# A change to a kernel

A Trainium2 kernel in raw Bass. Each change is traced through the code before it is run; then its result is given, and at the end why.

## The inputs

From the reference program:

~~~python
kernel_name = 'mk_conv_seq_d1_conv_nchw128_3d322e'
~~~

The reference program's inputs, by name, type and shape:

~~~text
x: float32 [32, 128, 56, 56]
L0_conv_w1: float32 [128, 128, 3, 3]
L0_conv_alpha1: float32 [1]
L0_conv_gamma1: float32 [128]
L0_conv_beta1: float32 [128]
L0_conv_w2: float32 [128, 128, 3, 3]
L0_conv_alpha2: float32 [1]
L0_conv_gamma2: float32 [128]
L0_conv_beta2: float32 [128]
~~~

## The kernel

This version passes the check below. Parts that the changes do not touch are left out, as marked.

~~~python
from contextlib import ExitStack
import concourse.bass as bass
import numpy as np
from concourse import mybir
F32 = mybir.dt.float32
F32R = mybir.dt.float32r
BF16 = mybir.dt.bfloat16
ALU = mybir.AluOpType
ACT = mybir.ActivationFunctionType
BN_EPS = 1e-5
Q_MIN, Q_MAX = -4.0, 3.0
ROUND = 12582912.0
SCALE = 24.0
SLOTS = 10
XBUFS = 7
ARENA_XBUFS = 6
KEPT = 4
HALVED = 2
def residual_block(nc, x, w1, alpha1, gamma1, beta1, w2, alpha2, gamma2, beta2, out):
    IMAGES, C, H, W = x.shape
    TAPS = w1.shape[2] * w1.shape[3]
    PIX = H * W
    GROUPS = 2
    G_TILES = 5
    TILES = GROUPS * G_TILES
    WINO = 4 * TILES
    N = TILES * W
    CHUNKS = [(40, 48), (48, 56)]
    NC = len(CHUNKS)
    PITCH = W + 1
    N_RUN = TILES * PITCH
    N_SIZE = (N_RUN + 7) // 8 * 8
    LEAD = 1
    M = 6
    PAIRS = M // 2
    QUAD = 4
    M_BANK = [[2, 4, 0, 6, 4, 2], [6, 4, 0, 2, 4, 6]]
    D_ROWS = H - WINO + 1
    D_PLANE = LEAD + D_ROWS * PITCH + 1
    P_PLANE = (LEAD + 2 * TILES * PITCH + 7) // 8 * 8
    D_SIZE = (D_PLANE + 7) // 8 * 8
    RELU_PARTS = [(WINO - 1, H), (0, WINO - 1)]
    NR = len(RELU_PARTS)
    SUMS = TAPS + 12
    WEIGHTS = TAPS + 15
    M_WEIGHT = [12, 15, 18, 21, 9, 6]
    NSQ = 3
    SUM_COLS = 4 + NC + 4
    COLS = SUM_COLS + NSQ
    SPILL = IMAGES - SLOTS
    STEPS = 2 * IMAGES
    AHEAD = 3
    PADS = 2 * (2 * PAIRS + 2) + 2
    LSQ_G = float(np.float32(1.0) / np.sqrt(np.float32(float(C * C * TAPS) * Q_MAX)))
# ... lines 55 to 57 left out
    y1_dram = nc.dram_tensor("conv1_spill", (SPILL, C, PIX), F32, kind="Internal").ap()
    y2_dram = nc.dram_tensor("conv2_spill", (SPILL, C, PIX), F32, kind="Internal").ap()
    with ExitStack() as ctx:
        def sb(name, shape, dt):
            return ctx.enter_context(nc.sbuf_tensor(name, shape, dt))
        def sem(name):
            return ctx.enter_context(nc.semaphore(name))
        slots = sb("slots", [C, SLOTS, W + PIX], F32)
        AT_W, AT_D = 0, PIX
        AT_QP = AT_D + 2 * D_SIZE + 2 * N_SIZE
        AT_V = AT_QP + 6 * N
        AT_P = AT_V + M * N
        TEMPS = AT_P + 2 * PAIRS * P_PLANE
        XBUF_AT = [AT_W, AT_QP + 6 * N - PIX, AT_V, AT_D, AT_P, TEMPS - PIX]
        size = TEMPS + 2 * N_SIZE
        assert WEIGHTS * C <= PIX and AT_D + PIX <= XBUF_AT[1] and 6 * N >= PIX
        assert AT_P + PIX <= AT_P + 3 * P_PLANE <= TEMPS - PIX
        base = (nc.sbuf_base + 31) // 32 * 32
        sb("plane_arena", [C, size], F32)
        def placed(name, n, dt, start):
            return nc.alloc_sbuf_tensor_at(name, [C, n], dt, offset=base + start * 4)
        w1T = nc.alloc_sbuf_tensor_at("w1T", [C, WEIGHTS, C], F32R, offset=base + AT_W * 4)
        w2_base = (nc.sbuf_base + 31) // 32 * 32
        sb("w2_arena", [C, PIX], F32)
        wT = [w1T, nc.alloc_sbuf_tensor_at("w2T", [C, WEIGHTS, C], F32R, offset=w2_base)]
        q_rows = placed("q_rows", 4 * N, F32, AT_QP)
        p_rows = placed("p_rows", 2 * N, F32, AT_QP + 4 * N)
        v_rows = placed("v_rows", M * N, F32, AT_V)
        v_plane = [[placed(f"v{k}_{part}", P_PLANE, F32R, AT_P + (2 * k + h) * P_PLANE) for k in range(PAIRS)]
                   for h, part in enumerate(("hi", "lo"))]
        d_plane = [placed(f"d_{part}", D_PLANE, F32R, AT_D + h * D_SIZE) for h, part in enumerate(("hi", "lo"))]
        m1, m3 = (placed(name, N_RUN, F32, AT_D + 2 * D_SIZE + k * N_SIZE) for k, name in enumerate(("m1", "m3")))
        d1, s1 = (placed(name, N_RUN, F32, TEMPS + k * N_SIZE) for k, name in enumerate(("d1", "s1")))
        xbuf = [placed(f"xbuf{b}", PIX, F32, XBUF_AT[b])[:, :] for b in range(ARENA_XBUFS)]
        xbuf.append(nc.alloc_sbuf_tensor_at("xbuf_w2", [C, PIX], F32, offset=w2_base)[:, :])
        ident = sb("ident", [C, C], BF16)
        alpha_in = sb("alpha_in", [C, 2], F32)
        gb = sb("gamma_beta", [C, 4], F32)
        alpha = sb("alpha_s", [C, 2], F32)
        alpha_squared = sb("alpha_squared", [C, 2], F32)
        tiny = sb("tiny", [C, 16], F32)
        minus_half = sb("minus_half", [C, 1], F32)
        affine = sb("affine", [C, 2, 2], F32)
        squares = sb("squares", [C, 2 * N], BF16)
        sums = [sb(f"sums{b}", [C, COLS], F32) for b in range(2)]
        totals = sb("totals", [C, 2, COLS], F32)
        minus_shift = sb("minus_shift", [C, 2], F32)
        psum = ctx.enter_context(nc.psum_tensor("conv_psum", [C, 8, 512], F32))
        w_raw = [slots[:, SLOTS - 1, W + k * C * TAPS:W + (k + 1) * C * TAPS] for k in range(2)]
        w_int = [slots[:, SLOTS - 2, W:W + C * SUMS // 2].bitcast(BF16),
                 nc.alloc_sbuf_tensor_at("w2_int", [C, SUMS * C], BF16,
                                         offset=w2_base + PIX * 4 - SUMS * C * 2)[:, :]]
        w_landed = [sem("w1_landed"), sem("w2_landed")]
        alpha_landed = sem("alpha_landed")
        small_landed = sem("small_landed")
        x0_top_landed = sem("x0_top_landed")
        x0_rest_landed = sem("x0_rest_landed")
        ident_zeroed = sem("ident_zeroed")
        ident_ready = sem("ident_ready")
        half_ready = sem("half_ready")
        pads_ready = sem("pads_ready")
        zeros_ready = sem("zeros_ready")
        dve_step = sem("dve_step")
        alpha_ready = sem("alpha_ready")
        w_int_ready = [sem("w1_int_ready"), sem("w2_int_ready")]
        transposed = sem("transposed")
        wT_ready = sem("wT_ready")
# ... lines 125 to 129 left out
        v_ready = sem("v_ready")
        hi_ready = [sem(f"hi{k}_ready") for k in range(PAIRS)]
        lo_ready = [sem(f"lo{k}_ready") for k in range(PAIRS)]
        direct_hi_ready = sem("direct_hi_ready")
        direct_lo_ready = sem("direct_lo_ready")
        relu_ready = sem("relu_ready")
        m_done = sem("m_done")
        outer_done = sem("outer_done")
        outer_rows_ready = sem("outer_rows_ready")
        m_copied = sem("m_copied")
        sums_ready = sem("sums_ready")
        rows_ready = sem("rows_ready")
        chunk_done = sem("chunk_done")
# ... lines 143 to 154 left out
        SR = 6
        RR = 4
        OR = 4
        OD = 2
        def slot(p, r0=0, r1=H):
            a, b = (r0 + 1) * W, (r1 + 1) * W
            if isinstance(p, int):
                return slots[:, p % SLOTS, a:b]
            return slots[:, bass.ds(p % SLOTS, 1), a:b].rearrange("c s n -> c (s n)")
        def every_fourth(p, r0):
            return slot(p, 0, WINO).rearrange("c (g r four w) -> c g r four w", g=GROUPS, four=4, w=W)[:, :, :, r0, :]
        def outer_two(p):
            rows = slot(p, 0, WINO).rearrange("c (r four w) -> c r four w", four=4, w=W)
            return rows[:, :, 0:4:3, :]
        def two_of_four(p, r0, first):
            rows = slot(p, r0, r0 + WINO).rearrange("c (r n) -> c r n", n=4 * W)
            return rows[:, :, first * W:(first + 2) * W]
        def dram_image(t, i):
            if isinstance(i, int):
                return t[i]
            return t[bass.ds(i, 1)].rearrange("b c n -> c (b n)")
        def rows_of(ap):
            return ap.rearrange("c (r w) -> c r w", w=W)
        def window(plane, r0, r1):
            at = LEAD + r0 * PITCH
            return plane[:, at:at + (r1 - r0) * PITCH].rearrange("c (r w) -> c r w", w=PITCH)[:, :, 0:W]
        def run_length(rows):
            return (rows * PITCH - 1 + 1) // 2 * 2
        def run(plane, r0, r1, shift):
            at = LEAD + r0 * PITCH + shift
            return plane[:, at:at + run_length(r1 - r0)]
        def bank_run(bank, rows):
            return psum[:, bank, 0:run_length(rows)]
        def bank_rows(bank, rows):
            at = bank * 512 - min(bank, 1)
            flat = psum.rearrange("c b n -> c (b n)")[:, at:at + rows * PITCH]
            col = min(bank, 1)
            return flat.rearrange("c (r w) -> c r w", w=PITCH)[:, :, col:col + W]
        def group_rows(bank):
            return psum[:, bank:bank + GROUPS, 0:G_TILES * PITCH].rearrange("c g (r w) -> c g r w", w=PITCH)[:, :, :, 0:W]
        G_RUN = run_length(G_TILES)
        def group_runs(bank):
            return psum[:, bank:bank + GROUPS, 0:G_RUN]
        def chunk_bank(b, j):
            return M_BANK[1 - b][0] + j
        def grouped(ap):
            return ap.rearrange("c (g n) -> c g n", g=GROUPS)[:, :, 0:G_RUN]
        def rows_in_group(ap, grp):
            return ap[:, grp * G_TILES * PITCH:(grp + 1) * G_TILES * PITCH].rearrange(
                "c (r w) -> c r w", w=PITCH)[:, :, 0:W]
        def pair_window(half, k):
            return window(v_plane[half][k], 0, 2 * TILES)
        def pair_rows(k):
            return rows_of(v_rows[:, 2 * k * N:2 * (k + 1) * N])
        W_LOTS = [[(0, 8), (8, 9), (9, 17), (17, SUMS)], [(0, 8), (8, 16), (16, SUMS)]]
        W_BANK = [[0, 1, 4, 5], [2, 3, 0]]
        EXPLICIT = 10
        TAKES = 6
        def w_bank(k, h):
            return psum[:, W_BANK[k][h], :].bitcast(BF16)
        def clip_taps(k):
            return nc.vector.tensor_scalar(w_raw[k], w_raw[k], tiny[:, 2 + k:3 + k], Q_MAX, ALU.mult, ALU.min)
        def round_taps(k):
            return nc.vector.tensor_scalar(w_raw[k], w_raw[k], Q_MIN, ROUND, ALU.max, ALU.add)
        def integer_taps(k):
            return nc.vector.tensor_scalar(w_int[k][:, 0:TAPS * C].rearrange("o (t c) -> o c t", t=TAPS),
                                           w_raw[k].rearrange("o (c t) -> o c t", t=TAPS),
                                           ROUND, None, ALU.subtract)
        SUM_OPS = 6
        def sum_taps(k, n):
            g0, g1, g2 = (w_int[k][:, kh * 3 * C:(kh + 1) * 3 * C] for kh in range(3))
            a, b, c, d = (w_int[k][:, (TAPS + 3 * j) * C:(TAPS + 3 * j + 3) * C] for j in range(4))
            out, in0, scalar, in1 = ((b, g2, 1.0, g0), (d, g2, 4.0, g0), (a, g1, 1.0, b), (b, g1, -1.0, b),
                                     (c, g1, 2.0, d), (d, g1, -2.0, d))[n]
            return nc.vector.scalar_tensor_tensor(out=out, in0=in0, scalar=scalar, in1=in1, op0=ALU.mult, op1=ALU.add)
        TURN = SLOTS - KEPT
        FINAL = ([(2 * SPILL + q, (2 * SPILL + q) % IMAGES, None) for q in range(TURN)]
                 + [(2 * SPILL + k % TURN, (SPILL + k) % IMAGES, k) for k in range(SPILL)]
                 + [(2 * SPILL + q, (2 * SPILL + q) % IMAGES, None) for q in range(TURN, SLOTS)])
        def parts_of(j):
            return [(0, H)] if j < IMAGES - HALVED else [(0, H // 2), (H // 2, H)]
        PARTS_BEFORE = [sum(len(parts_of(i)) for i in range(j)) for j in range(IMAGES + 1)]
        def stored(j):
            return out_stored[j % XBUFS], 16 * sum(len(parts_of(i)) for i in range(j % XBUFS, j + 1, XBUFS))
        block = ctx.enter_context(nc.Block())
        @block.sync
        def _(sp):
            def squared_through(g):
                sp.wait_ge(squared, g * NSQ + (NSQ + 1))
            for k, a in enumerate((alpha1, alpha2)):
                sp.dma_start(alpha_in[:, k:k + 1], a.rearrange("(a n) -> a n", a=1).to_broadcast([C, 1])
                             ).then_inc(alpha_landed, 16)
            sp.dma_start(w_raw[0], w1.rearrange("o c a b -> o (c a b)")).then_inc(w_landed[0], 16)
            top = (WINO - 1) * W
            sp.dma_start(slot(0, WINO - 1, H), xi[0, :, top:PIX]).then_inc(x0_rest_landed, 16)
            sp.dma_start(slot(0, 0, WINO - 1), xi[0, :, 0:top]).then_inc(x0_top_landed, 16)
            sp.dma_start(slot(1), xi[1]).then_inc(x_landed[1], 16)
            sp.dma_start(w_raw[1], w2.rearrange("o c a b -> o (c a b)")).then_inc(w_landed[1], 16)
            sp.dma_start(slot(2), xi[2]).then_inc(x_landed[0], 16)
            def phase1_load(m, b, old=None, lot=None):
                sp.wait_ge(qp_ready, (m - 2) * 2 + 2)
                if isinstance(m, int) and m == SLOTS - 2:
                    sp.wait_ge(wT_ready, TAKES)
                if isinstance(m, int) and m == SLOTS - 1:
                    sp.wait_ge(w_int_ready[1], 1)
                if old is not None:
                    squared_through(old)
                    sp.wait_ge(y1_stored[b], lot * 16 + 16)
                sp.dma_start(slot(m), dram_image(xi, m)).then_inc(x_landed[b], 16)
            def phase1_store(k, b, lot):
                squared_through(k)
                if not (isinstance(lot, int) and lot == 0):
                    sp.wait_ge(y1_stored[b], lot * 16)
                sp.dma_start(dram_image(y1_dram, k), slot(k)).then_inc(y1_stored[b], 16)
            FIRST = SLOTS - AHEAD
            for k in range(FIRST):
# ... lines 271 to 280 left out
            for b in range(2):
                sp.wait_ge(y1_stored[b], 16 * (SPILL // 2))
            def phase2_load(m, b, old, lot):
                sp.wait_ge(relu_ready, (m - 2) * NR + NR)
                squared_through(old + IMAGES)
                sp.wait_ge(y2_stored[b], lot * 16 + 16)
                sp.dma_start(slot(m + SPILL), dram_image(y1_dram, old)).then_inc(y1_landed[b], 16)
            def phase2_store(k, b, lot):
                squared_through(k + IMAGES)
                if not (isinstance(lot, int) and lot == 0):
                    sp.wait_ge(y2_stored[b], lot * 16)
                sp.dma_start(dram_image(y2_dram, k), slot(k + SPILL)).then_inc(y2_stored[b], 16)
            for k in range(FIRST):
                phase2_store(k, k % 2, k // 2)
# ... lines 295 to 302 left out
            def load_residual(j):
                sp.dma_start(xbuf[j % XBUFS], xi[FINAL[j][1]]).then_inc(res_landed[j % XBUFS], 16)
            def load_y2(j):
                sp.wait_ge(*stored(j - TURN))
                sp.dma_start(slot(FINAL[j][0]), y2_dram[FINAL[j][2]]).then_inc(y2_landed[j % XBUFS], 16)
            sp.wait_ge(m_done, IMAGES * QUAD + 1)
            load_residual(0)
            sp.wait_ge(v_ready, STEPS * PAIRS)
            load_residual(1)
            for k in range(PAIRS):
                sp.wait_ge(lo_ready[k], STEPS)
            load_residual(2)
            sp.wait_ge(chunk_done, STEPS * NC)
            sp.wait_ge(sums_ready, STEPS * SR - 2)
            load_residual(3)
            sp.wait_ge(m_done, STEPS * QUAD)
            load_residual(4)
            for b in range(2):
                sp.wait_ge(y2_stored[b], 16 * (SPILL // 2))
            sp.wait_ge(outer_done, STEPS * OD)
            load_residual(5)
            load_residual(6)
# ... lines 325 to 329 left out
                    load_y2(j + TURN)
            for j in range(IMAGES - XBUFS, IMAGES):
                sp.wait_ge(*stored(j))
        @block.gpsimd
        def _(pool):
            nc.gpsimd.memset(minus_half[:, :], -0.5).then_inc(half_ready, 1)
            nc.gpsimd.memset(ident[:, :], 0.0).then_inc(ident_zeroed, 1)
            pool.wait_ge(ident_zeroed, 1)
            nc.gpsimd.affine_select(out=ident[:, :], in_=ident[:, :], compare_op=ALU.not_equal, fill=1.0, base=0,
                                    pattern=[[-1, C]], channel_multiplier=1).then_inc(ident_ready, 1)
            for plane in (*v_plane[0], *v_plane[1], *d_plane):
                nc.gpsimd.memset(plane[:, 0:LEAD].bitcast(F32), 0.0).then_inc(pads_ready, 1)
                rows = (plane.shape[1] - LEAD) // PITCH
                nc.gpsimd.memset(plane[:, LEAD:LEAD + rows * PITCH].rearrange("c (r w) -> c r w", w=PITCH)
                                 [:, :, W:PITCH].bitcast(F32), 0.0).then_inc(pads_ready, 1)
            for plane in d_plane:
                nc.gpsimd.memset(plane[:, D_PLANE - 1:D_PLANE].bitcast(F32), 0.0).then_inc(pads_ready, 1)
            def lo_of_pair(g, k):
                pool.wait_ge(hi_ready[k], g + 1)
                nc.gpsimd.tensor_tensor(pair_window(1, k), pair_rows(k), pair_window(0, k).bitcast(F32),
                                        ALU.subtract).then_inc(lo_ready[k], 1)
            pool.wait_ge(half_ready, 1)
            for k in range(2):
                lo_of_pair(k * IMAGES, 0)
                lo_of_pair(k * IMAGES, 1)
                with pool.Fori(k * IMAGES, (k + 1) * IMAGES - 1) as g:
                    pool.wait_ge(direct_lo_ready, g + 2)
                    lo_of_pair(g, 2)
                    lo_of_pair(g + 1, 0)
                    lo_of_pair(g + 1, 1)
                lo_of_pair((k + 1) * IMAGES - 1, 2)
                pool.wait_ge(var_ready, k + 1)
                nc.gpsimd.tensor_tensor(tiny[:, 1:2], tiny[:, 0:1], minus_half[:, :], ALU.pow).then_inc(powed, 1)
        @block.scalar
        def _(act):
            for k, v in enumerate((gamma1, beta1, gamma2, beta2)):
                act.dma_start(gb[:, k:k + 1], v.rearrange("(c n) -> c n", n=1)).then_inc(small_landed, 16)
            def take(k, h, first, end, plane, scale):
                n = end - first
                nc.scalar.activation(wT[k][:, first:end, :],
                                     w_bank(k, h)[:, plane * C:(plane + n) * C].rearrange("c (t o) -> c t o", o=C),
                                     ACT.Copy, scale=scale).then_inc(wT_ready, 1)
            def take_w1():
                act.wait_ge(transposed, 1)
                take(0, 0, 0, 8, 0, SCALE)
                act.wait_ge(transposed, 2)
                take(0, 1, 8, 9, 0, SCALE)
                take(0, 0, 9, 12, 0, SCALE / 4)
                act.wait_ge(transposed, 3)
                take(0, 2, 12, 18, 0, -SCALE / 6)
                take(0, 2, 18, 20, 6, SCALE / 24)
                act.wait_ge(transposed, 4)
                take(0, 3, 20, 24, 0, SCALE / 24)
# ... lines 383 to 393 left out
            def hi_pair(g, k):
                act.wait_ge(v_ready, g * PAIRS + (k + 1))
                if not (isinstance(g, int) and g == 0):
                    if k < 2:
                        act.wait_ge(m_done, g * QUAD + (2 * k + 2 - QUAD))
                    else:
                        act.wait_ge(outer_done, g * OD)
                nc.scalar.copy(pair_window(0, k), pair_rows(k)).then_inc(hi_ready[k], 1)
            def hi_direct(g, p):
                if not (isinstance(g, int) and g == 0):
                    act.wait_ge(chunk_done, g * NC)
                nc.scalar.copy(window(d_plane[0], 0, D_ROWS),
                               rows_of(slot(p + SLOTS, WINO - 1))).then_inc(direct_hi_ready, 1)
            def take_m(g, b, j):
                if not (isinstance(g, int) and g == 0):
                    act.wait_ge(sums_ready, g * SR + (2 * j + 2 - SR))
                act.wait_ge(m_done, g * QUAD + (2 * j + 1))
                nc.scalar.copy(grouped((m1, m3)[j][:, :]), group_runs(M_BANK[b][2 * j])).then_inc(m_copied, 1)
            def take_chunk(g, p, b, j):
                r0, r1 = CHUNKS[j]
                col = 4 + j
                act.wait_ge(chunk_done, g * NC + (j + 1))
                nc.scalar.activation(rows_of(slot(p + SLOTS, r0, r1)), bank_rows(chunk_bank(b, j), r1 - r0), ACT.Identity,
                                     accum_out=sums[b][:, col:col + 1]).then_inc(evac_done, 1)
            def square(g, p, b, phase, part, last=False):
                order = g * NSQ + (-1, 1, 2 if last else 3)[part]
                if part == 0 and isinstance(g, int) and g % IMAGES == 0:
                    order = g * NSQ
                if not (isinstance(order, int) and order == 0):
                    act.wait_ge(squared, order)
                if part == 0:
                    act.wait_ge(evac_done, g * NC + NC)
                    y, n = slot(p + 2 * SLOTS, WINO, H), (H - WINO) * W
                    into = squares[:, 0:n]
                elif part == 1:
                    act.wait_ge(rows_ready, g * RR + RR)
                    y, n = two_of_four(p + SLOTS, 0, 1), 2 * N
                    into = squares[:, 0:n].rearrange("c (r n) -> c r n", n=2 * W)
                else:
                    act.wait_ge(outer_rows_ready, g * OR + OR)
                    y, n = outer_two(p + SLOTS), 2 * N
                    into = squares[:, 0:n].rearrange("c (r two w) -> c r two w", two=2, w=W)
                col = SUM_COLS + part
                nc.scalar.activation(into, y, ACT.Square,
                                     bias=minus_shift[:, phase:phase + 1],
                                     accum_out=sums[b][:, col:col + 1]).then_inc(squared, 1)
            def relu(m, part):
                y = slot(m + SPILL, *RELU_PARTS[part])
                nc.scalar.activation(y, y, ACT.Relu, bias=affine[:, 0, 1:2],
                                     scale=affine[:, 0, 0:1]).then_inc(relu_ready, 1)
            def step(g, p, b, phase, first=False, last=False, input_ready=None, relu_next=None):
                take_m(g, b, 0)
                hi_pair(g, 2)
                if not last:
                    hi_pair(g + 1, 0)
                take_m(g, b, 1)
                if not first:
                    square(g - 1, p + (SLOTS - 1), 1 - b, phase, 2)
                if not last:
                    hi_pair(g + 1, 1)
                if relu_next is not None:
                    relu_next()
                if not last:
                    if not first:
                        act.wait_ge(totalled, g)
                    take_chunk(g + 1, p + 1, 1 - b, 0)
                square(g, p, b, phase, 1)
                if not last:
                    take_chunk(g + 1, p + 1, 1 - b, 1)
                    if input_ready is not None:
                        input_ready()
                        hi_direct(g + 2, p + 2)
                    square(g + 1, p + 1, 1 - b, phase, 0)
                if last:
                    square(g, p, b, phase, 2, last=True)
            def phase1(n, b, lot, **kind):
                def x_ready():
                    act.wait_ge(x_landed[b], lot * 16 + 16)
                step(n, n, b, 0, input_ready=x_ready, **kind)
            act.wait_ge(x0_rest_landed, 16)
            hi_direct(0, 0)
            take_w1()
            hi_pair(0, 0)
            hi_pair(0, 1)
            for j in range(NC):
                take_chunk(0, 0, 0, j)
            act.wait_ge(x_landed[1], 16)
            hi_direct(1, 1)
            act.wait_ge(shift_ready, 1)
            square(0, 0, 0, 0, 0)
            phase1(0, 0, 0, first=True)
            phase1(1, 1, 1)
            with act.Fori(1, (IMAGES - 2) // 2) as i:
                for b in range(2):
                    phase1(i * 2 + b, b, i + b)
            step(IMAGES - 2, IMAGES - 2, 0, 0)
            step(IMAGES - 1, IMAGES - 1, 1, 0, last=True)
            for h in range(3):
                take_w2(h)
            def phase2(m, b, first=False, last=False, landed=None, more=True):
                def relu_next():
                    if landed is not None:
                        act.wait_ge(y1_landed[b], landed * 16)
                    for part in range(NR):
                        relu(m + 2, part)
                def relu_over():
                    act.wait_ge(relu_ready, m * NR + 3 * NR)
                step(m + IMAGES, m + SPILL, b, 1, first, last, relu_over if more else None,
                     relu_next if more else None)
            act.wait_ge(affine_ready, 1)
            relu(0, 0)
            act.wait_ge(relu_ready, 1)
            hi_direct(IMAGES, SPILL)
            relu(0, 1)
            hi_pair(IMAGES, 0)
            relu(1, 0)
            hi_pair(IMAGES, 1)
            relu(1, 1)
            for j in range(NC):
                take_chunk(IMAGES, SPILL, 0, j)
            act.wait_ge(relu_ready, 2 * NR)
            hi_direct(IMAGES + 1, SPILL + 1)
            act.wait_ge(shift_ready, 2)
# ... lines 517 to 528 left out
            for j, (p, image, _) in enumerate(FINAL):
                for n, (r0, r1) in enumerate(parts_of(j)):
                    count = PARTS_BEFORE[j] + n + 1
                    act.wait_ge(added, count)
                    z = slot(p, r0, r1)
                    nc.scalar.activation(z, z, ACT.Relu, bias=affine[:, 1, 1:2]).then_inc(final_ready, 1)
                    act.wait_ge(final_ready, count)
                    if j >= XBUFS and n == 0:
                        act.wait_ge(*stored(j - XBUFS))
                    act.dma_start(oi[image][:, r0 * W:r1 * W], z).then_inc(out_stored[j % XBUFS], 16)
        @block.vector
        def _(dve):
            steps = [0]
            def link(ins):
                steps[0] += 1
                ins.then_inc(dve_step, 1)
                dve.wait_ge(dve_step, steps[0])
# ... lines 546 to 555 left out
            def stt(out, in0, scalar, in1):
                return nc.vector.scalar_tensor_tensor(out=out, in0=in0, scalar=scalar, in1=in1,
                                                      op0=ALU.mult, op1=ALU.add)
            def at_least(semaphore, count):
                if not (isinstance(count, int) and count == 0):
                    dve.wait_ge(semaphore, count)
            def q_of(j, n=1):
                return q_rows[:, :].rearrange("c (i f) -> c i f", f=4 * W)[:, :, j * W:(j + n) * W]
            def p_of(j):
                return p_rows[:, :].rearrange("c (i f) -> c i f", f=2 * W)[:, :, j * W:(j + 1) * W]
            def make_front(g, p, between=None):
                v = [rows_of(v_rows[:, k * N:(k + 1) * N]) for k in range(M)]
                at_least(v_ready, g * PAIRS)
                stt(q_rows[:, :], slot(p, -1, WINO - 1), -4.0, slot(p, 1, WINO + 1)).then_inc(qp_ready, 1)
                def first_pair():
                    dve.wait_ge(qp_ready, g * 2 + 1)
                    at_least(lo_ready[0], g)
                    nc.vector.tensor_tensor(v[0], q_of(2), q_of(1), ALU.add)
                    nc.vector.tensor_tensor(v[1], q_of(2), q_of(1), ALU.subtract).then_inc(v_ready, 1)
                def make_p():
                    nc.vector.tensor_tensor(p_rows[:, :].rearrange("c (i f) -> c i f", f=2 * W), two_of_four(p, 0, 2),
                                            two_of_four(p, 0, 0), ALU.subtract).then_inc(qp_ready, 1)
                if between is None:
                    first_pair()
                    make_p()
                else:
                    make_p()
                    first_pair()
                    between()
                dve.wait_ge(qp_ready, g * 2 + 2)
                at_least(lo_ready[1], g)
                stt(v[2], p_of(0), 2.0, p_of(1))
                stt(v[3], p_of(0), -2.0, p_of(1)).then_inc(v_ready, 1)
            def make_outer(g):
                at_least(lo_ready[2], g)
                both = v_rows[:, 4 * N:6 * N].rearrange("c (two r w) -> c r two w", two=2, w=W)
                q4 = q_rows[:, :].rearrange("c (i four w) -> c i four w", four=4, w=W)
                nc.vector.tensor_tensor(both, q4[:, :, 2:4, :], q4[:, :, 0:2, :], ALU.subtract).then_inc(v_ready, 1)
            def lo_direct(g, p):
                dve.wait_ge(direct_hi_ready, g + 1)
                nc.vector.tensor_tensor(window(d_plane[1], 0, D_ROWS), rows_of(slot(p, WINO - 1)),
                                        window(d_plane[0], 0, D_ROWS).bitcast(F32),
                                        ALU.subtract).then_inc(direct_lo_ready, 1)
            m2, m3_banks, m4 = ([group_runs(M_BANK[b][k]) for b in range(2)] for k in (1, 2, 3))
            d, s = grouped(d1[:, :]), grouped(s1[:, :])
            def first_difference(g, b):
                at_least(outer_rows_ready, g * OR - 2 if not (isinstance(g, int) and g == 0) else 0)
                dve.wait_ge(m_copied, g * 2 + 1)
                dve.wait_ge(m_done, g * QUAD + 2)
                nc.vector.tensor_tensor(s, grouped(m1[:, :]), m2[b], ALU.add).then_inc(sums_ready, 1)
                at_least(outer_rows_ready, g * OR)
                nc.vector.tensor_tensor(d, grouped(m1[:, :]), m2[b], ALU.subtract).then_inc(sums_ready, 1)
            def second_difference(g, b):
                dve.wait_ge(m_copied, g * 2 + 2)
                dve.wait_ge(m_done, g * QUAD + 4)
                nc.vector.tensor_tensor(m3_banks[b], grouped(m3[:, :]), m4[b], ALU.subtract).then_inc(sums_ready, 1)
                dve.wait_ge(sums_ready, g * SR + 3)
                nc.vector.tensor_tensor(m4[b], grouped(m3[:, :]), m4[b], ALU.add).then_inc(sums_ready, 1)
            def row(g, p, b, r, bank, scalar, in1, ready):
                for grp in range(GROUPS):
                    col = r + grp * (4 + NC)
                    in0 = psum[:, bank + grp, 0:G_TILES * PITCH].rearrange("c (r w) -> c r w", w=PITCH)[:, :, 0:W]
                    nc.vector.scalar_tensor_tensor(out=every_fourth(p, r)[:, grp, :, :], in0=in0, scalar=scalar,
                                                   in1=rows_in_group(in1, grp), op0=ALU.mult, op1=ALU.add,
                                                   accum_out=sums[b][:, col:col + 1]).then_inc(ready, 1)
            def inner_rows(g, p, b):
                row(g, p, b, 1, M_BANK[b][2], 2.0, d1, rows_ready)
                dve.wait_ge(sums_ready, g * SR + 4)
                row(g, p, b, 2, M_BANK[b][3], 4.0, s1, rows_ready)
                dve.wait_ge(rows_ready, g * RR + GROUPS)
                stt(d, m3_banks[b], 8.0, d).then_inc(sums_ready, 1)
                dve.wait_ge(rows_ready, g * RR + RR)
                stt(s, m4[b], 1.0, s).then_inc(sums_ready, 1)
            def outer_row(g, p, b, j):
                dve.wait_ge(outer_done, g * OD + (j + 1))
                dve.wait_ge(sums_ready, g * SR + SR)
                row(g, p, b, (0, 3)[j], M_BANK[b][QUAD + j], 1.0, (s1, d1)[j], outer_rows_ready)
            def add_totals(g, b, phase, last=False):
                dve.wait_ge(squared, g * NSQ + (NSQ if last else NSQ + 1))
                at_least(totalled, g)
                nc.vector.tensor_tensor(totals[:, phase, :], totals[:, phase, :], sums[b][:, :],
                                        ALU.add).then_inc(totalled, 1)
            def find_shift(g, phase):
                dve.wait_ge(evac_done, g * NC + NC)
                link(nc.vector.reduce_sum(tiny[:, 13:14], sums[0][:, 4:4 + NC], mybir.AxisListType.X))
                nc.vector.tensor_scalar(minus_shift[:, phase:phase + 1], tiny[:, 13:14], -1.0 / ((H - WINO) * W), None,
                                        ALU.mult).then_inc(shift_ready, 1)
            def step(g, p, b, phase, first=False, last=False, input_ready=None, extra=None):
                first_difference(g, b)
                second_difference(g, b)
                inner_rows(g, p, b)
                if not last:
                    make_outer(g + 1)
                if not first and not last:
                    add_totals(g - 1, 1 - b, phase)
                if extra is not None:
                    extra()
                if input_ready is not None:
                    input_ready()
                    make_front(g + 2, p + 2, lambda: outer_row(g, p, b, 0))
                    lo_direct(g + 2, p + 2)
                else:
                    outer_row(g, p, b, 0)
                outer_row(g, p, b, 1)
                if last:
                    add_totals(g - 1, 1 - b, phase)
            def batchnorm_affine(phase):
# ... lines 663 to 674 left out
                link(nc.vector.tensor_scalar(t, var, 0.0, alpha_squared[:, phase:phase + 1], ALU.max, ALU.mult))
                nc.vector.tensor_scalar(v, t, BN_EPS, None, ALU.add).then_inc(var_ready, 1)
                link(nc.vector.tensor_scalar(minus_mean, total, -1.0 / n, None, ALU.mult))
                dve.wait_ge(small_landed, 4 * 16)
# ... lines 679 to 684 left out
                nc.vector.tensor_scalar(affine[:, phase, 1:2], minus_mean, affine[:, phase, 0:1], be,
                                        ALU.mult, ALU.add).then_inc(affine_ready, 1)
            def phase1(n, b, lot, first=False, extra=None):
                def x_ready():
                    dve.wait_ge(x_landed[b], lot * 16 + 16)
                step(n, n, b, 0, first, input_ready=x_ready, extra=extra)
            def clip_w2():
                dve.wait_ge(w_landed[1], 16)
                link(clip_taps(1))
            def round_w2():
                link(round_taps(1))
            def integer_w2():
                integer_taps(1).then_inc(w_int_ready[1], 1)
            def sum_w2(n):
                def one():
                    if n == 0:
                        dve.wait_ge(w_int_ready[1], 1)
                    if n < SUM_OPS - 1:
                        link(sum_taps(1, n))
                    else:
                        sum_taps(1, n).then_inc(w_int_ready[1], 1)
                return one
            dve.wait_ge(w_landed[0], 16)
            link(clip_taps(0))
            link(round_taps(0))
            integer_taps(0).then_inc(w_int_ready[0], 1)
            lo_direct(0, 0)
            dve.wait_ge(w_int_ready[0], 1)
            for n in range(SUM_OPS - 1):
                link(sum_taps(0, n))
            sum_taps(0, SUM_OPS - 1).then_inc(w_int_ready[0], 1)
            dve.wait_ge(zeros_ready, 2)
            dve.wait_ge(x0_top_landed, 16)
# ... lines 718 to 720 left out
            make_front(1, 1)
            find_shift(0, 0)
            lo_direct(1, 1)
            phase1(0, 0, 0, first=True)
            phase1(1, 1, 1, extra=clip_w2)
            phase1(2, 0, 1, extra=round_w2)
            phase1(3, 1, 2, extra=integer_w2)
            for n in range(4, EXPLICIT):
                phase1(n, n % 2, n // 2 + n % 2, extra=sum_w2(n - 4))
            with dve.Fori(EXPLICIT // 2, (IMAGES - 2) // 2) as i:
                for b in range(2):
                    phase1(i * 2 + b, b, i + b)
            step(IMAGES - 2, IMAGES - 2, 0, 0)
            step(IMAGES - 1, IMAGES - 1, 1, 0, last=True)
            add_totals(IMAGES - 1, 1, 0, last=True)
            batchnorm_affine(0)
            def phase2(m, b, first=False):
                def relu_over():
                    dve.wait_ge(relu_ready, m * NR + 3 * NR)
                step(m + IMAGES, m + SPILL, b, 1, first, input_ready=relu_over)
            lo_direct(IMAGES, SPILL)
            dve.wait_ge(relu_ready, NR)
            make_front(IMAGES, SPILL)
            make_outer(IMAGES)
            dve.wait_ge(relu_ready, 2 * NR)
            make_front(IMAGES + 1, SPILL + 1)
            find_shift(IMAGES, 1)
# ... lines 748 to 771 left out
        def _(pe):
            def transpose_lot(k, h):
                first, end = W_LOTS[k][h]
                for t in range(first, end):
                    last = nc.tensor.transpose(w_bank(k, h)[:, (t - first) * C:(t - first + 1) * C],
                                               w_int[k][:, t * C:(t + 1) * C], ident[:, :])
                last.then_inc(transposed, 1)
            def product(g, b, w, k):
                for grp in range(GROUPS):
                    for kw in range(3):
                        for half in range(2):
                            r0 = (k % 2) * TILES + grp * G_TILES
                            last = nc.tensor.matmul(bank_run(M_BANK[b][k] + grp, G_TILES),
                                                    w[:, M_WEIGHT[k] + kw, :],
                                                    run(v_plane[half][k // 2], r0, r0 + G_TILES, kw - 1),
                                                    start=(kw == 0 and half == 0),
                                                    stop=(kw == 2 and half == 1))
                return last
            def inner_products(g, b, w):
                first_step = isinstance(g, int) and g == 0
                for k in range(QUAD):
                    if k == 0:
                        pe.wait_ge(lo_ready[0], g + 1)
                    if k == 2:
                        pe.wait_ge(lo_ready[1], g + 1)
                    if k == 3:
                        pe.wait_ge(evac_done, g * NC + NC)
                    if not first_step:
                        if k == 0:
                            pe.wait_ge(sums_ready, g * SR)
                        if k == 1:
                            pe.wait_ge(outer_rows_ready, g * OR - 2)
                        if k == 3:
                            pe.wait_ge(outer_rows_ready, g * OR)
                    product(g, b, w, k).then_inc(m_done, 1)
            def outer_products(g, b, w, last=False):
                pe.wait_ge(lo_ready[2], g + 1)
                pe.wait_ge(sums_ready, g * SR + 2)
                product(g, b, w, QUAD).then_inc(outer_done, 1)
                if last:
                    pe.wait_ge(m_copied, g * 2 + 1)
                else:
                    pe.wait_ge(evac_done, g * NC + 2 * NC)
                product(g, b, w, QUAD + 1).then_inc(outer_done, 1)
            taps = sorted(((kh, kw) for kh in range(3) for kw in range(3)), key=lambda t: t != (1, 1))
            def chunk(g, b, j, w):
                if j == 0:
                    pe.wait_ge(direct_lo_ready, g + 1)
                    if not (isinstance(g, int) and g % IMAGES == 0):
                        pe.wait_ge(m_copied, g * 2 - 1)
                for n, (kh, kw) in enumerate(taps):
                    r0 = CHUNKS[j][0] + kh - 1
                    r1 = min(H, CHUNKS[j][1] + kh - 1)
                    for half in range(2):
                        last = nc.tensor.matmul(bank_run(chunk_bank(b, j), r1 - r0),
                                                w[:, kh * 3 + kw, :],
                                                run(d_plane[half], r0 - WINO + 1, r1 - WINO + 1, kw - 1),
                                                start=(n == 0 and half == 0), stop=(n == TAPS - 1 and half == 1))
                last.then_inc(chunk_done, 1)
            def chunks(g, b, w):
                for j in range(NC):
                    chunk(g, b, j, w)
            def convolve(g, b, w):
                inner_products(g, b, w)
                chunks(g + 1, 1 - b, w)
                outer_products(g, b, w)
            pe.wait_ge(ident_ready, 1)
            pe.wait_ge(w_int_ready[0], 1)
            transpose_lot(0, 0)
            transpose_lot(0, 1)
            pe.wait_ge(wT_ready, 2)
            pe.wait_ge(pads_ready, PADS)
            chunk(0, 0, 0, wT[0])
            pe.wait_ge(w_int_ready[0], 2)
            transpose_lot(0, 2)
            transpose_lot(0, 3)
            chunk(0, 0, 1, wT[0])
            pe.wait_ge(wT_ready, TAKES)
            convolve(0, 0, wT[0])
            convolve(1, 1, wT[0])
# ... lines 852 to 856 left out
            outer_products(IMAGES - 1, 1, wT[0], last=True)
            pe.wait_ge(w_int_ready[1], 2)
            pe.wait_ge(sums_ready, IMAGES * SR)
            for h in range(3):
                transpose_lot(1, h)
            pe.wait_ge(wT_ready, 2 * TAKES)
            chunks(IMAGES, 0, wT[1])
            with pe.Fori(IMAGES // 2, IMAGES - 1) as i:
# ... lines 865 to 869 left out
_INS = ["x", "L0_conv_w1", "L0_conv_alpha1", "L0_conv_gamma1", "L0_conv_beta1",
        "L0_conv_w2", "L0_conv_alpha2", "L0_conv_gamma2", "L0_conv_beta2"]
def kernel(**inputs):
# ... lines 873 to 876 left out
    for name in _INS:
        a = np.ascontiguousarray(inputs[name])
        arrays[f"in_{name}"] = a
        args.append(nc.dram_tensor(f"in_{name}", a.shape, mybir.dt.from_np(a.dtype), kind="ExternalInput").ap())
    o = nc.dram_tensor("out", arrays["in_x"].shape, F32, kind="ExternalOutput").ap()
# ... lines 882 to 885 left out
~~~

## The check

Each version is built for the chip and then run in the instruction-level simulator with its race detector on. The run must end, and the outputs must be finite and agree with the reference within bounds. A version can fail by a data race, a semaphore race, a deadlock, NaN or inf, wrong values, a read of memory that it has not written, or a refusal by the build. The simulator fills memory that was never written with NaN and refuses most reads of bytes that still belong to an earlier tile.

## Change 1, to the kernel above

~~~diff
--- before.py
+++ after.py
@@ -41,6 +41,7 @@
     D_SIZE = (D_PLANE + 7) // 8 * 8
     RELU_PARTS = [(WINO - 1, H), (0, WINO - 1)]
     NR = len(RELU_PARTS)
+    SPLIT = CHUNKS[0][1] + 2
     SUMS = TAPS + 12
     WEIGHTS = TAPS + 15
     M_WEIGHT = [12, 15, 18, 21, 9, 6]
@@ -63,14 +64,15 @@
         def sem(name):
             return ctx.enter_context(nc.semaphore(name))
         slots = sb("slots", [C, SLOTS, W + PIX], F32)
-        AT_W, AT_D = 0, PIX
-        AT_QP = AT_D + 2 * D_SIZE + 2 * N_SIZE
+        AT_W, AT_QP = 0, PIX
         AT_V = AT_QP + 6 * N
-        AT_P = AT_V + M * N
+        AT_D = AT_V + 4 * N
+        AT_V2 = AT_D + 2 * D_SIZE + 2 * N_SIZE
+        AT_P = AT_V2 + 2 * N
         TEMPS = AT_P + 2 * PAIRS * P_PLANE
-        XBUF_AT = [AT_W, AT_QP + 6 * N - PIX, AT_V, AT_D, AT_P, TEMPS - PIX]
+        XBUF_AT = [AT_W, AT_QP, AT_V, AT_P - PIX, AT_P, TEMPS - PIX]
         size = TEMPS + 2 * N_SIZE
-        assert WEIGHTS * C <= PIX and AT_D + PIX <= XBUF_AT[1] and 6 * N >= PIX
+        assert WEIGHTS * C <= PIX <= 6 * N and AT_V + PIX <= AT_P - PIX
         assert AT_P + PIX <= AT_P + 3 * P_PLANE <= TEMPS - PIX
         base = (nc.sbuf_base + 31) // 32 * 32
         sb("plane_arena", [C, size], F32)
@@ -82,7 +84,7 @@
         wT = [w1T, nc.alloc_sbuf_tensor_at("w2T", [C, WEIGHTS, C], F32R, offset=w2_base)]
         q_rows = placed("q_rows", 4 * N, F32, AT_QP)
         p_rows = placed("p_rows", 2 * N, F32, AT_QP + 4 * N)
-        v_rows = placed("v_rows", M * N, F32, AT_V)
+        v_rows = [placed("v_inner_rows", 4 * N, F32, AT_V), placed("v_outer_rows", 2 * N, F32, AT_V2)]
         v_plane = [[placed(f"v{k}_{part}", P_PLANE, F32R, AT_P + (2 * k + h) * P_PLANE) for k in range(PAIRS)]
                    for h, part in enumerate(("hi", "lo"))]
         d_plane = [placed(f"d_{part}", D_PLANE, F32R, AT_D + h * D_SIZE) for h, part in enumerate(("hi", "lo"))]
@@ -97,6 +99,7 @@
         alpha_squared = sb("alpha_squared", [C, 2], F32)
         tiny = sb("tiny", [C, 16], F32)
         minus_half = sb("minus_half", [C, 1], F32)
+        minus_round = sb("minus_round", [C, 1], F32)
         affine = sb("affine", [C, 2, 2], F32)
         squares = sb("squares", [C, 2 * N], BF16)
         sums = [sb(f"sums{b}", [C, COLS], F32) for b in range(2)]
@@ -115,6 +118,8 @@
         ident_zeroed = sem("ident_zeroed")
         ident_ready = sem("ident_ready")
         half_ready = sem("half_ready")
+        minus_round_ready = sem("minus_round_ready")
+        w_rounded = [sem("w1_rounded"), sem("w2_rounded")]
         pads_ready = sem("pads_ready")
         zeros_ready = sem("zeros_ready")
         dve_step = sem("dve_step")
@@ -133,6 +138,9 @@
         direct_hi_ready = sem("direct_hi_ready")
         direct_lo_ready = sem("direct_lo_ready")
         relu_ready = sem("relu_ready")
+        first_relu_ready = sem("first_relu_ready")
+        first_hi_ready = sem("first_hi_ready")
+        first_lo_ready = sem("first_lo_ready")
         m_done = sem("m_done")
         outer_done = sem("outer_done")
         outer_rows_ready = sem("outer_rows_ready")
@@ -205,7 +213,9 @@
         def pair_window(half, k):
             return window(v_plane[half][k], 0, 2 * TILES)
         def pair_rows(k):
-            return rows_of(v_rows[:, 2 * k * N:2 * (k + 1) * N])
+            if k == 2:
+                return rows_of(v_rows[1][:, :])
+            return rows_of(v_rows[0][:, 2 * k * N:2 * (k + 1) * N])
         W_LOTS = [[(0, 8), (8, 9), (9, 17), (17, SUMS)], [(0, 8), (8, 16), (16, SUMS)]]
         W_BANK = [[0, 1, 4, 5], [2, 3, 0]]
         EXPLICIT = 10
@@ -217,9 +227,9 @@
         def round_taps(k):
             return nc.vector.tensor_scalar(w_raw[k], w_raw[k], Q_MIN, ROUND, ALU.max, ALU.add)
         def integer_taps(k):
-            return nc.vector.tensor_scalar(w_int[k][:, 0:TAPS * C].rearrange("o (t c) -> o c t", t=TAPS),
-                                           w_raw[k].rearrange("o (c t) -> o c t", t=TAPS),
-                                           ROUND, None, ALU.subtract)
+            return nc.scalar.activation(w_int[k][:, 0:TAPS * C].rearrange("o (t c) -> o c t", t=TAPS),
+                                        w_raw[k].rearrange("o (c t) -> o c t", t=TAPS),
+                                        ACT.Identity, bias=minus_round[:, :])
         SUM_OPS = 6
         def sum_taps(k, n):
             g0, g1, g2 = (w_int[k][:, kh * 3 * C:(kh + 1) * 3 * C] for kh in range(3))
@@ -309,10 +319,11 @@
             load_residual(0)
             sp.wait_ge(v_ready, STEPS * PAIRS)
             load_residual(1)
-            for k in range(PAIRS):
+            for k in range(2):
                 sp.wait_ge(lo_ready[k], STEPS)
+            sp.wait_ge(chunk_done, STEPS * NC)
             load_residual(2)
-            sp.wait_ge(chunk_done, STEPS * NC)
+            sp.wait_ge(lo_ready[2], STEPS)
             sp.wait_ge(sums_ready, STEPS * SR - 2)
             load_residual(3)
             sp.wait_ge(m_done, STEPS * QUAD)
@@ -333,6 +344,7 @@
         @block.gpsimd
         def _(pool):
             nc.gpsimd.memset(minus_half[:, :], -0.5).then_inc(half_ready, 1)
+            nc.gpsimd.memset(minus_round[:, :], -ROUND).then_inc(minus_round_ready, 1)
             nc.gpsimd.memset(ident[:, :], 0.0).then_inc(ident_zeroed, 1)
             pool.wait_ge(ident_zeroed, 1)
             nc.gpsimd.affine_select(out=ident[:, :], in_=ident[:, :], compare_op=ALU.not_equal, fill=1.0, base=0,
@@ -369,6 +381,10 @@
                 nc.scalar.activation(wT[k][:, first:end, :],
                                      w_bank(k, h)[:, plane * C:(plane + n) * C].rearrange("c (t o) -> c t o", o=C),
                                      ACT.Copy, scale=scale).then_inc(wT_ready, 1)
+            def integers(k):
+                act.wait_ge(minus_round_ready, 1)
+                act.wait_ge(w_rounded[k], 1)
+                integer_taps(k).then_inc(w_int_ready[k], 1)
             def take_w1():
                 act.wait_ge(transposed, 1)
                 take(0, 0, 0, 8, 0, SCALE)
@@ -472,6 +488,7 @@
                 step(n, n, b, 0, input_ready=x_ready, **kind)
             act.wait_ge(x0_rest_landed, 16)
             hi_direct(0, 0)
+            integers(0)
             take_w1()
             hi_pair(0, 0)
             hi_pair(0, 1)
@@ -483,7 +500,10 @@
             square(0, 0, 0, 0, 0)
             phase1(0, 0, 0, first=True)
             phase1(1, 1, 1)
-            with act.Fori(1, (IMAGES - 2) // 2) as i:
+            phase1(2, 0, 1)
+            integers(1)
+            phase1(3, 1, 2)
+            with act.Fori(2, (IMAGES - 2) // 2) as i:
                 for b in range(2):
                     phase1(i * 2 + b, b, i + b)
             step(IMAGES - 2, IMAGES - 2, 0, 0)
@@ -501,9 +521,18 @@
                 step(m + IMAGES, m + SPILL, b, 1, first, last, relu_over if more else None,
                      relu_next if more else None)
             act.wait_ge(affine_ready, 1)
-            relu(0, 0)
+            def relu_rows(r0, r1):
+                y = slot(SPILL, r0, r1)
+                return nc.scalar.activation(y, y, ACT.Relu, bias=affine[:, 0, 1:2], scale=affine[:, 0, 0:1])
+            def hi_rows(r0, r1):
+                return nc.scalar.copy(window(d_plane[0], r0 - (WINO - 1), r1 - (WINO - 1)), rows_of(slot(SPILL, r0, r1)))
+            relu_rows(WINO - 1, SPLIT).then_inc(first_relu_ready, 1)
+            act.wait_ge(first_relu_ready, 1)
+            act.wait_ge(chunk_done, IMAGES * NC)
+            hi_rows(WINO - 1, SPLIT).then_inc(first_hi_ready, 1)
+            relu_rows(SPLIT, H).then_inc(relu_ready, 1)
             act.wait_ge(relu_ready, 1)
-            hi_direct(IMAGES, SPILL)
+            hi_rows(SPLIT, H).then_inc(direct_hi_ready, 1)
             relu(0, 1)
             hi_pair(IMAGES, 0)
             relu(1, 0)
@@ -564,7 +593,7 @@
             def p_of(j):
                 return p_rows[:, :].rearrange("c (i f) -> c i f", f=2 * W)[:, :, j * W:(j + 1) * W]
             def make_front(g, p, between=None):
-                v = [rows_of(v_rows[:, k * N:(k + 1) * N]) for k in range(M)]
+                v = [rows_of(v_rows[0][:, k * N:(k + 1) * N]) for k in range(QUAD)]
                 at_least(v_ready, g * PAIRS)
                 stt(q_rows[:, :], slot(p, -1, WINO - 1), -4.0, slot(p, 1, WINO + 1)).then_inc(qp_ready, 1)
                 def first_pair():
@@ -580,15 +609,15 @@
                     make_p()
                 else:
                     make_p()
+                    between()
                     first_pair()
-                    between()
                 dve.wait_ge(qp_ready, g * 2 + 2)
                 at_least(lo_ready[1], g)
                 stt(v[2], p_of(0), 2.0, p_of(1))
                 stt(v[3], p_of(0), -2.0, p_of(1)).then_inc(v_ready, 1)
             def make_outer(g):
                 at_least(lo_ready[2], g)
-                both = v_rows[:, 4 * N:6 * N].rearrange("c (two r w) -> c r two w", two=2, w=W)
+                both = v_rows[1][:, :].rearrange("c (two r w) -> c r two w", two=2, w=W)
                 q4 = q_rows[:, :].rearrange("c (i four w) -> c i four w", four=4, w=W)
                 nc.vector.tensor_tensor(both, q4[:, :, 2:4, :], q4[:, :, 0:2, :], ALU.subtract).then_inc(v_ready, 1)
             def lo_direct(g, p):
@@ -692,9 +721,7 @@
                 dve.wait_ge(w_landed[1], 16)
                 link(clip_taps(1))
             def round_w2():
-                link(round_taps(1))
-            def integer_w2():
-                integer_taps(1).then_inc(w_int_ready[1], 1)
+                round_taps(1).then_inc(w_rounded[1], 1)
             def sum_w2(n):
                 def one():
                     if n == 0:
@@ -706,8 +733,7 @@
                 return one
             dve.wait_ge(w_landed[0], 16)
             link(clip_taps(0))
-            link(round_taps(0))
-            integer_taps(0).then_inc(w_int_ready[0], 1)
+            round_taps(0).then_inc(w_rounded[0], 1)
             lo_direct(0, 0)
             dve.wait_ge(w_int_ready[0], 1)
             for n in range(SUM_OPS - 1):
@@ -724,7 +750,7 @@
             phase1(0, 0, 0, first=True)
             phase1(1, 1, 1, extra=clip_w2)
             phase1(2, 0, 1, extra=round_w2)
-            phase1(3, 1, 2, extra=integer_w2)
+            phase1(3, 1, 2)
             for n in range(4, EXPLICIT):
                 phase1(n, n % 2, n // 2 + n % 2, extra=sum_w2(n - 4))
             with dve.Fori(EXPLICIT // 2, (IMAGES - 2) // 2) as i:
@@ -738,7 +764,14 @@
                 def relu_over():
                     dve.wait_ge(relu_ready, m * NR + 3 * NR)
                 step(m + IMAGES, m + SPILL, b, 1, first, input_ready=relu_over)
-            lo_direct(IMAGES, SPILL)
+            def lo_rows(r0, r1):
+                part = [window(plane, r0 - (WINO - 1), r1 - (WINO - 1)) for plane in d_plane]
+                return nc.vector.tensor_tensor(part[1], rows_of(slot(SPILL, r0, r1)), part[0].bitcast(F32),
+                                               ALU.subtract)
+            dve.wait_ge(first_hi_ready, 1)
+            lo_rows(WINO - 1, SPLIT).then_inc(first_lo_ready, 1)
+            dve.wait_ge(direct_hi_ready, IMAGES + 1)
+            lo_rows(SPLIT, H).then_inc(direct_lo_ready, 1)
             dve.wait_ge(relu_ready, NR)
             make_front(IMAGES, SPILL)
             make_outer(IMAGES)
@@ -815,8 +848,12 @@
                 product(g, b, w, QUAD + 1).then_inc(outer_done, 1)
             taps = sorted(((kh, kw) for kh in range(3) for kw in range(3)), key=lambda t: t != (1, 1))
             def chunk(g, b, j, w):
+                first_of_second = isinstance(g, int) and g == IMAGES
+                if first_of_second and j == 0:
+                    pe.wait_ge(first_lo_ready, 1)
+                elif first_of_second or j == 0:
+                    pe.wait_ge(direct_lo_ready, g + 1)
                 if j == 0:
-                    pe.wait_ge(direct_lo_ready, g + 1)
                     if not (isinstance(g, int) and g % IMAGES == 0):
                         pe.wait_ge(m_copied, g * 2 - 1)
                 for n, (kh, kw) in enumerate(taps):
~~~

### Trace

1. The diff, hunk by hunk.
- `SPLIT = 48 + 2 = 50`.
- Arena offsets, `XBUF_AT` and asserts change. `v_rows` becomes two tensors, used by `pair_rows`, `make_front` and `make_outer`.
- New tile `minus_round`. New semaphores `minus_round_ready`, `w_rounded[2]`, `first_relu_ready`, `first_hi_ready`, `first_lo_ready`.
- `integer_taps` moves from Vector to Scalar.
- SP tail: the waits before residual loads 2 and 3 are regrouped.
- GpSimd: one memset of `-ROUND`.
- Scalar: `integers(0)`, `integers(1)`; steps 2 and 3 are peeled and `Fori` starts at 2; the first relu and hi copy of phase 2 are split at row 50.
- Vector: `between()` moves before `first_pair()`; `round_taps` increments `w_rounded`; `lo_direct(IMAGES, ...)` is split.
- PE: `chunk` for g = IMAGES waits per chunk.

2. Layout, with C = 128 and H = W = 56 (PIX 3136). N = 560, N_SIZE = 576, D_SIZE = 976, P_PLANE = 1144. Words: w1T 0, q 3136, p 5376, inner v 6496, d_hi 8736, d_lo 9712, m1 10688, m3 11264, outer v 11840, planes 12960, TEMPS 19824. The sum before AT_P is again 12960, so `size` is unchanged. The asserts give 3072 <= 3136 <= 3360, 9632 <= 9824 and 16096 <= 16392 <= 16688. All starts are multiples of 8 words, hence of 32 bytes.

3. Space in bytes: slots 127680, arena 83904, w2 12544, squares 2240, ident 256, and small tiles of roughly 550 when padded. That makes about 227200 against 229376. The base and lines 55 to 57 are not printed. Growth is one [C,1] tile, at most 32 bytes, so roughly 2 KB remain by this count.

4. Does a residual DMA overwrite live bytes?
- xbuf1 is 3136..6272, q and p only. `sp.wait_ge(v_ready, STEPS * PAIRS)` follows every q/p read, because the last increment is the last `make_outer`.
- xbuf2 is 6496..9632, inner v plus most of d_hi. `lo_ready[0]` and `lo_ready[1]` at STEPS cover both v readers, since Pool waited on `hi_ready`. d_hi's last reader is PE, and `chunk_done >= STEPS*NC` now stands before load 2.
- xbuf3 is 9824..12960: d_lo, m1, m3, outer v. It has chunk_done, `lo_ready[2]`, and `STEPS * SR - 2`, which is the fourth sums increment of the last step, after the m1 and m3 reads.
- xbuf4 and xbuf5 lie where they lay, with their waits kept. The six ranges are disjoint.

5. `integer_taps` on Scalar. The Trainium skill (ScalarE: Activation LUTs) gives `func(scale*in+bias)` as one fused multiply-add in fp32 with a [128,1] pointer bias. Input is 12582912 plus an integer in -4..3, the bias is exactly -12582912, and the result fits BF16. Both operands are SBUF with two free dims. `minus_round` is written by Pool and guarded by `act.wait_ge(minus_round_ready, 1)`.

6. Start-up cycle? Scalar: `hi_direct(0,0)`, then waits `w_rounded[0]`. Vector: clip, linked, then round increments it, and only then `lo_direct(0,0)` waits direct_hi 1, already issued. Vector next waits `w_int_ready[0] >= 1`, from Scalar, and increments it to 2 after the sums. PE waits 1 and then 2. The second increment is ordered after the first, so no wait can be met by the wrong one.

7. w2. Vector clips in step 1 and rounds in step 2, before `make_front(4)`. Scalar waits after step 2. Does Vector's extra in step 2 need Scalar beyond that point? `add_totals(1)` waits squared >= 7. Squares by count: (0,0)=1, (0,1)=2, (1,0)=3, (0,2)=4, (1,1)=5, (2,0)=6, (1,2)=7, the last inside Scalar's step 2. No cycle. `sum_w2(0)` in step 4 waits `w_int_ready[1] >= 1`. SP loads slot 9 on the same wait, and Scalar's increment there follows its own reads of both w_raw halves and, through `w_rounded`, Vector's. Slot 8 with w1_int still waits for six takes.

8. Peeled steps: `Fori(1,..)` at i = 1 gave (2, 0, 1) and (3, 1, 2); the explicit calls are identical, and the loop continues at 4. No special case for integer g fires, as g and g+1 are at most 4.

9. `between()` first. In step g, `outer_row(g,..,0)` waits outer_done g*2+1 before v of g+2 exists. PE reaches it after `chunks(g+1)`, which needs direct_lo g+2 (made in Vector step g-1), and after lo_ready[2] g+1. That needs hi_pair(g,2), whose v_ready is 3g+3, produced in step g-1. Scalar's hi_pair(g+1,0) and (g+1,1) wait 3g+4 and 3g+5, also from step g-1. None needs v_ready 3g+7. Example g = 0: v_ready is 6 after make_outer(1), and Scalar's step 0 asks for at most 5. No deadlock; the q/p waits remain before their readers, and the row writes slot p while the front reads slot p+2.

10. Phase 2, first image. Scalar relus rows 39..49, waits `first_relu_ready` and `chunk_done >= IMAGES*NC`, and copies to d_hi rows 0..10. It relus 50..55, raising relu_ready to 1, then copies to d_hi 11..16, raising direct_hi to IMAGES+1. relu(0,1) makes relu_ready 2, so later counts hold. The last window ends at 1 + 17*57 = 970 <= 971.

11. Vector's `lo_rows(39,50)` follows `first_hi_ready`, which itself follows the PE's last read of d_lo. The rest follows direct_hi. Concurrent Scalar writes touch only rows 50..55 and d rows 11..16, disjoint.

12. Does chunk 0 read past row 10? The greatest start is kh = 2, kw = 2: at = 1 + 2*57 + 1 = 116, length 456, last element 571. Row 10 begins at 571, and row 10 is real row 49, covered by SPLIT = 50. This is closed by one row. Chunk 1 takes the `elif first_of_second` branch and waits direct_lo IMAGES+1.

13. Chunk 0 now starts sooner; who still uses banks 6 and 7? Vector's outer rows of step IMAGES-1 precede its `first_lo_ready` increment, so bank 6 and 7 reads are finished. take_chunk(IMAGES, j=0) writes slot rows 40..47: lo's first part is done because PE waited for it, and `make_front` reading row 40 is closed by hi_pair(IMAGES,1) waiting v_ready 3*IMAGES+2. j = 1 writes 48..55 after direct_lo.

14. Partly hidden: batchnorm_affine, kernel, take_w2 and a few loops; none of the changed names is visible there, and no guess is made.

15. Weighing: no fault followed from any step. The riskiest new access is PE's chunk 0 run ending at element 571 under `first_lo_ready`, closed by `SPLIT = CHUNKS[0][1] + 2`. Next is xbuf2 over d_hi, closed by the moved `chunk_done` wait. The forecast is a pass; what remains in doubt is the unprinted lines.

Verdict before the run: it passes the check (chance of passing: 88 in 100).

### Result

The version passed the check.

## Why change 1 passed

A near version failed with a data race:

~~~text
RaceCondition: Single-core race (core 0)
READ(d_hi_61) without proper synchronization with prior op WRITE(d_hi_61) which is Activation instruction #374, but this READ is only synchronized with Activation instructions through #372.
Prior Instruction I-1188 : ACT TensorCopy wait:S[relu_ready]>=1 out=[dt.float32r@d_hi_61_set+571:[[971, 128], [57, 7], [1, 56]]] in=[dt.float32@slots_set+9184:[[31920, 128], [1, 392]]]  update:S[direct_hi_ready]++1
[cut]
~~~

From that version to this one:

~~~diff
--- before.py
+++ after.py
@@ -42,5 +42,5 @@
     RELU_PARTS = [(WINO - 1, H), (0, WINO - 1)]
     NR = len(RELU_PARTS)
-    SPLIT = CHUNKS[0][1] + 1
+    SPLIT = CHUNKS[0][1] + 2
     SUMS = TAPS + 12
     WEIGHTS = TAPS + 15
~~~

The tight place is PE's first chunk of the second convolution. `first_lo_ready` releases it before the rest of `d_hi` and `d_lo` is written.

At `kh` = 2, `kw` = 2 the run starts at 1 + 2*57 + 1 = 116. Its length is `run_length(8)` = 456, so it ends at element 571 = 1 + 10*57, the first pixel of plane row 10 (image row 49). `SPLIT = CHUNKS[0][1] + 2` = 50 puts image rows 39 to 49, plane rows 0 to 10, into the first `hi_rows` and `lo_rows`. Chunk 1 waits for `direct_lo_ready`.

With `+ 1`, SPLIT is 49 and the second copy starts at element 571. The message prints that write: `d_hi_61_set+571`, 7 rows, `update:S[direct_hi_ready]++1`. The read is ordered only through Activation #372, likely the first `hi_rows`. The cut message does not name the reader; it is likely the chunk 0 matmul.

The race rule comes from the message; the extent comes from the code. The one element feeds output position 455, a pad column that `bank_rows` drops. A wrong output from the near version is therefore unlikely (not run on a chip).

The trace in hindsight. The forecast was right. Step 12 decided it: start 116, length 456, last element 571, which `SPLIT` = 50 covers by one row. Step 11 is false in "Concurrent Scalar writes touch only rows 50..55 and d rows 11..16". `relu(0, 1)` follows with no wait on Vector and can write slot rows 0..38 meanwhile; those are still disjoint from 39..49. The other counts hold on recount, among them the 12960 before `AT_P`, the six residual ranges and squared = 7. The pass settles step 3's open space total for this build. Step 14 rested on left-out lines.

To carry over. When one wait over a whole plane is split into per-chunk waits, compute the last element that the first chunk's longest shifted run reads, row shift, column shift and even rounding included, and check that the first part writes it, even if its result is discarded.
